# A change to a kernel

A Trainium2 kernel in Tile. Each change is traced through the code before it is run; then its result is given, and at the end why.

## The inputs

The reference program's inputs, by name, type and shape:

~~~text
x: float32 [4, 256, 256]
ctx_512: float32 [4, 64, 64]
g_xattn: float32 [4]
g_ffn: float32 [4]
L0_xattn_Wq: float32 [2048, 256]
L0_xattn_w_kc_q: float32 [16, 128, 192]
L0_xattn_w_kc_kv: float32 [16, 128, 64]
L0_xattn_W_qr: float32 [16, 192, 64]
L0_xattn_W_kr: float32 [16, 64, 64]
L0_xattn_Wo: float32 [256, 2048]
L0_ffn_gate_w: float32 [16, 256]
L0_ffn_gate_b: float32 [16]
L0_ffn_w1: float32 [16, 176, 256]
L0_ffn_b1: float32 [16, 176]
L0_ffn_w2: float32 [16, 256, 176]
L0_ffn_b2: float32 [16, 256]
L0_ffn_w3: float32 [16, 176, 256]
L0_ffn_b3: float32 [16, 176]
L0_ffn_ws1: float32 [352, 256]
L0_ffn_bs1: float32 [352]
L0_ffn_ws2: float32 [256, 352]
L0_ffn_bs2: float32 [256]
L0_ffn_ws3: float32 [352, 256]
L0_ffn_bs3: float32 [352]
L1_xattn_Wq: float32 [2048, 256]
L1_xattn_w_kc_q: float32 [16, 128, 192]
L1_xattn_w_kc_kv: float32 [16, 128, 64]
L1_xattn_W_qr: float32 [16, 192, 64]
L1_xattn_W_kr: float32 [16, 64, 64]
L1_xattn_Wo: float32 [256, 2048]
L1_ffn_w1: float32 [1024, 256]
L1_ffn_b1: float32 [1024]
L1_ffn_w2: float32 [256, 1024]
L1_ffn_b2: float32 [256]
L2_xattn_Wq: float32 [256, 256]
L2_xattn_Wkv_expand: float32 [512, 64]
L2_xattn_Wout: float32 [256, 256]
L2_ffn_weight: float32 [256, 256]
L2_ffn_bias: float32 [256]
L3_xattn_Wq: float32 [256, 256]
L3_xattn_Wkv_expand: float32 [512, 64]
L3_xattn_Wout: float32 [256, 256]
L3_ffn_gate_w: float32 [256, 8]
L3_ffn_w_gate_up: float32 [8, 256, 1024]
L3_ffn_w_down: float32 [8, 512, 256]
L3_ffn_shared_gate_up: float32 [256, 1024]
L3_ffn_shared_down: float32 [512, 256]
~~~

## The kernel

This version passes the check below. Parts that the changes do not touch are left out, as marked.

~~~python
from contextlib import ExitStack
from itertools import zip_longest
import numpy as np
import concourse.bass as bass
import concourse.tile as tile
from concourse import mybir
from concourse.masks import make_identity
from concourse._compat import with_exitstack
F32 = mybir.dt.float32
BF16 = mybir.dt.bfloat16
F16 = mybir.dt.float16
I32 = mybir.dt.int32
# ... lines 13 to 16 left out
P = 128
B, S, D = 4, 256, 256
T = B * S
NT = T // P
TH = 512
NG = T // TH
TPG = TH // P
L, DC = 64, 64
NH, DK, CQ, CQH, R = 16, 128, 192, 96, 64
NP = NH // 2
NQ = NH // 4
EPS = 1e-5
NEG = -1e30
LOWEST = -3e38
# ... lines 31 to 37 stand in the diff
def _blocks(experts, keep):
    return (T * keep + experts * (P - 1)) // P
NB0, NB3 = _blocks(E0, K0), _blocks(E3, K3)
SURE0, SURE3 = 55, 20
HOT0 = 3
W0U = 4 * F0
# ... lines 44 to 54 stand in the diff
    nc = tc.nc
    const = ctx.enter_context(tc.tile_pool(name="const", bufs=1))
    sb = ctx.enter_context(tc.tile_pool(name="sb", bufs=2))
    dram = ctx.enter_context(tc.tile_pool(name="dram", bufs=1, space=bass.MemoryType.DRAM))
    psum = ctx.enter_context(tc.tile_pool(name="psum", bufs=2, space=bass.MemoryType.PSUM))
    def ps_mm():
        return psum.tile([P, 512], F32, tag="mm", name="mm", bufs=4)
    def ps_wide():
        return psum.tile([P, 2, 512], F32, tag="wide", name="wide", bufs=2)
    def t4(shape, name, dtype=F32):
        return sb.tile(shape, dtype, tag="t4", name=name, bufs=6)
    def region(tag, cols, name):
        return sb.tile([P, cols], F32, tag=tag, name=name, bufs=1)
    class Carver:
        def __init__(self, *regions):
            self.left = list(regions)
        def __call__(self, shape, dtype=F32):
            n = int(np.prod(shape[1:]))
            words = n if dtype in (F32, I32) else (n + 1) // 2
            i = next(i for i, r in enumerate(self.left) if r.shape[1] >= words)
            cut = self.left[i][: shape[0], :words]
            self.left[i] = self.left[i][:, words:]
            if dtype != F32:
                cut = cut.bitcast(dtype)[:, :n]
            if len(shape) == 3:
                return cut.rearrange("p (a b) -> p a b", a=shape[1])
            if len(shape) == 4:
                return cut.rearrange("p (a b c) -> p a b c", a=shape[1], b=shape[2])
            return cut
    def small(shape, name, bufs=3, dtype=F32):
# ... lines 85 to 93 stand in the diff
    stream = const.tile([P, NT, D], F32, tag="x", name="x")
    x = [stream[:, t, :] for t in range(NT)]
    big = const.tile([P, BIG], F32, tag="big", name="big")
    def load_x(t, engine):
        engine.dma_start(out=x[t], in_=a["x"][t * P : (t + 1) * P, :])
    for t in range(TPG):
        load_x(t, nc.scalar if t % 2 else nc.sync)
    ident = const.tile([P, P], F32, tag="ident", name="ident")
    make_identity(nc, ident)
    ones = const.tile([P, P], F32, tag="ones", name="ones")
    nc.gpsimd.memset(ones, 1.0)
    eps = const.tile([P, 1], F32, tag="eps", name="eps")
    nc.gpsimd.memset(eps, EPS)
    def output_bias(name, src):
        c = const.tile([P, D], F32, tag="b2", name=name)
        nc.gpsimd.dma_start(out=c[: src.shape[0]], in_=src)
        return c
    fixed = const.tile([P, FIXED], F32, tag="fixed", name="fixed")
    fixed16 = const.tile([P, FIXED16], F16, tag="fixed16", name="fixed16")
    left, left16 = [fixed], [fixed16]
    def take(n, pieces=left):
        cut, pieces[0] = pieces[0][:, :n], pieces[0][:, n:]
        return cut
    ropek = take(2 * DC).rearrange("p (k d) -> p k d", k=2)
    gates = take(8)
    gate0 = take(2 * E0).rearrange("p (c e) -> p c e", c=2)
    gate0_b = take(E0)
    b1_1 = take(8)
    gate3 = take(2 * E3).rearrange("p (c e) -> p c e", c=2)
    which = take(4)
    block = take(NB0)
    full = take(8)
# ... lines 126 to 133 stand in the diff
    upto = take(E0 * E0, left16).rearrange("p (e f) -> p e f", e=E0)
    ones16 = const.tile([P, P], F16, tag="ones16", name="ones16")
# ... lines 136 to 142 stand in the diff
    def whole(src, parts=P):
        def load(w):
            nc.sync.dma_start(out=w[:parts, : src.shape[1]], in_=src)
        return load
    def halves(src, n):
# ... lines 148 to 153 left out
    def head_attention(layer, quant):
        def load(w):
            nc.sync.dma_start(out=w[:, :1024], in_=a[f"L{layer}_q_out"])
            nc.sync.dma_start(out=w[:DC, 1024:1536], in_=a[f"L{layer}_kv"])
            if quant:
                nc.sync.dma_start(
                    out=w[:, 1536:2048].rearrange("p (c d) -> p c d", c=2),
                    in_=a["L2_weight"].rearrange("(c p) d -> p c d", p=P),
# ... lines 162 to 168 stand in the diff
    loads += [(f"L1_wo{i}", whole(a["L1_wo"][i])) for i in range(2)]
    loads += [(f"L1_w{i}", whole(a[f"L1_w{i}"])) for i in (1, 2)]
    loads += [("L2", head_attention(2, True)), ("L3", head_attention(3, False))]
    loads += [("L3_sgu", halves(a["L3_shared_gate_up"], 2)), ("L3_sd", halves(a["L3_shared_down"], 4))]
    loaded: dict = {}
    at = [0, 0]
    def issue(upto=C_SLOTS):
        while at[0] < len(loads) and at[0] - at[1] < upto:
            name, load = loads[at[0]]
            w = sb.tile([P, 2048], F32, tag="C", name=f"w_{name}", bufs=C_SLOTS)
            load(w)
            loaded[name] = w
            at[0] += 1
    def used(name):
        del loaded[name]
        at[1] += 1
# ... lines 185 to 191 stand in the diff
            )
    def load_experts3(lo, hi, after=None):
        for e in range(lo, hi):
            w = big[:, e * W3 : (e + 1) * W3]
            for name, at, n in (("w_gate_up", 0, 2), ("w_down", 4 * F3, 4)):
                src = a[f"L3_{name}"][e]
                ld = nc.sync.dma_start(
                    out=w[:, at : at + n * src.shape[1]].rearrange("p (c f) -> p c f", c=n),
                    in_=src.rearrange("(c p) f -> p c f", p=P),
                )
                if after is not None:
                    tc.add_manual_dep(
# ... lines 204 to 206 left out
                        reason="not beside the sums' loads",
                    )
    w_att = big[:, :HALF]
# ... lines 210 to 215 left out
    for t in range(TPG, NT):
# ... lines 217 to 219 left out
    nc.sync.dma_start(out=w_kv0, in_=a["L0_kv"])
    issue()
    nc.sync.dma_start(out=w_o0, in_=a["L0_wo"])
    nc.sync.dma_start(out=fixed, in_=a["fixed"])
    nc.sync.dma_start(out=fixed16, in_=a["fixed16"])
# ... lines 225 to 232 stand in the diff
        rot = work[:, B * P : B * (P + DC)].rearrange("p (b d) -> p b d", b=B)
        nc.gpsimd.memset(bd_v, 0.0)
        hd = DC // 2
        cos_k = ropek[:, 0:1, :].to_broadcast([P, B, DC])
        nc.vector.tensor_tensor(kvr, ctx2, cos_k, ALU.mult)
        for lo, hi in ((0, hd), (hd, 0)):
            sin_k = ropek[:, 1:2, lo : lo + hd].to_broadcast([P, B, hd])
            nc.vector.tensor_tensor(rot[:, :, lo : lo + hd], ctx2[:, :, hi : hi + hd], sin_k, ALU.mult)
        nc.vector.tensor_tensor(kvr, kvr, rot, ALU.add)
        yield
        for j in range(2):
            rows = slice(j * L, (j + 1) * L)
            nc.vector.tensor_copy(bd_v[rows, :, j * DC : (j + 1) * DC], kvr[rows])
        yield
        ps = ps_mm()
        for b in range(B):
            nc.tensor.transpose(ps[:, b * P : (b + 1) * P], bd_v[:, b, :], ident)
        nc.scalar.copy(bd_k.rearrange("p b l -> p (b l)"), ps)
        yield
        ps = ps_mm()
        for b in range(B):
            nc.tensor.transpose(ps[:DC, b * P : (b + 1) * P], ctx2[:, b, :], ident)
        nc.scalar.copy(ctxT.rearrange("d b j l -> d (b j l)"), ps[:DC, :])
        yield
        bias_t = sb.tile([P, 512], F32, tag="low", name="bias_t", bufs=1)[:96, : 2 * F0]
# ... lines 258 to 264 stand in the diff
        yield
        nc.vector.tensor_copy(bias_0, bias_t)
        for rows in (slice(32, 64), slice(64, 96), slice(64, 96)):
            nc.vector.tensor_tensor(bias_t[rows], bias_t[rows], bias_0[rows], ALU.subtract)
            nc.vector.tensor_copy(bias_0[rows], bias_t[rows])
            yield
        zeros = t4([P, 1024], "zeros")
        nc.gpsimd.memset(zeros, 0.0)
        for half in range(2):
            zeroed(sums0[1][half * TH : (half + 1) * TH], zeros)
        for sums in (*sums0, *sums3):
            zeroed(sums[T:], zeros)
        yield
    sums0 = [dram.tile([T + P, D], F32, tag=f"sums0{i}", name=f"sums0{i}") for i in range(2)]
    sums3 = [dram.tile([T + P, D], F32, tag="sums3", name="sums3")]
    def zeroed(rows, zeros):
        nc.sync.dma_start(out=rows.rearrange("(p r) d -> p (r d)", p=P), in_=zeros[:, : rows.shape[0] * D // P])
# ... lines 282 to 287 left out
    def layernorm(g, scalar=False):
        mv = small([P, TPG, 2], "mv")
        for i in range(TPG):
            st = small([P, 6], "st")
# ... lines 292 to 296 left out
        xn = []
# ... lines 298 to 301 left out
            n = sb.tile([P, D], F32, tag="xn", name="xn", bufs=6)
# ... lines 303 to 311 left out
    def transposed(tiles, dtype=F32):
        xT = sb.tile([P, 2, TH], dtype, tag="xT", name="xT", bufs=2)
# ... lines 314 to 319 left out
    def normalised():
        out = []
        for g in range(NG):
            xn = layernorm(g)
            out.append((transposed(xn), xn))
        return out
    def mm2(ps, w, xT):
        for c in range(2):
            nc.tensor.matmul(ps, w(c), xT[:, c, :], start=(c == 0), stop=(c == 1))
# ... lines 329 to 353 left out
    def gated_add(t, ps, gate):
        nc.vector.scalar_tensor_tensor(x[t], ps, gate, x[t], ALU.mult, ALU.add)
    def in_flight(scores, attend, gate, beside=iter(())):
# ... lines 357 to 487 left out
    def latent_attend(qcT, wvo, gate, swapped=False, beside=iter(())):
# ... lines 489 to 530 left out
    def attention0(gate):
        xT = [transposed(layernorm(0))]
# ... lines 533 to 603 left out
        for n in range(6 * NQ + 2):
# ... lines 605 to 607 left out
            if f < NQ:
# ... lines 609 to 611 left out
                if m % 3 == 1 and f >= NQ - 2:
                    next(output)
            if wide is None:
# ... lines 615 to 621 left out
            if n >= 6:
                next(later, None)
        tanh = nc.scalar.activation(tg, gates, AF.Tanh)
        tc.add_manual_dep(
            tanh.ins,
            last[-1].ins.name,
            mybir.DependencyInfo(mybir.DependencyClass.NoSync, mybir.DependencyReason.SCHED_ONLY),
# ... lines 629 to 638 stand in the diff
        for h8 in range(2):
            w_kcT = loaded[f"L1_qk{h8}"][:CQH].rearrange("q (h s k) -> q h s k", h=NP, s=2)
            ps = ps_mm()
            for i in range(4):
# ... lines 643 to 652 left out
            used(f"L1_qk{h8}")
            yield
        used("L1_qr")
        w_kr = loaded["L1_kv"][:, NH * DC : NH * DC + NP * DC].rearrange("r (i d) -> r i d", i=NP)
        folded = t4([DK, NP, 2, DC], "folded")
# ... lines 658 to 664 left out
        for j, ps in enumerate(pss):
            evacuate(folded[:, :, j, :], ps.rearrange("k (i d) -> k i d", i=NP))
        folded = folded.rearrange("k i j d -> k (i j) d")
# ... lines 668 to 688 left out
    def attention1(gate):
# ... lines 690 to 692 left out
        def queries(g):
            xn = layernorm(g)
            yield
            xT = transposed(xn)
# ... lines 697 to 702 left out
        for _ in queries(0):
            pass
        latent_attend(qcT, wvo, gate, beside=zip_longest(queries(1), ternary))
        for _ in ternary:
            pass
    def keys_values(layer, kbd, vbd):
        kept[layer] = kbd, vbd = (
            kbd.rearrange("p (h b i l) -> p h b i l", h=2, b=B, i=4),
            vbd.rearrange("p (b r j d) -> p b r j d", b=B, r=NP, j=2),
        )
# ... lines 713 to 744 left out
    def attention23(layer, gate, beside):
# ... lines 746 to 750 left out
        def queries(g):
            xn = layernorm(g, layer == 3)
            yield
            xT = transposed(xn)
# ... lines 755 to 761 left out
        for _ in queries(0):
# ... lines 763 to 815 left out
            cT = sb.tile([P, 2 * P], F32, tag="xn", name="ctxTok", bufs=6)
# ... lines 817 to 823 left out
        in_flight(scores, attend, gate, zip_longest(queries(1), beside))
        if layer == 3:
            used("L3")
    def beside2(keys):
        for i in range(NT + 3):
            if i == NT + 1:
                kept["rounded"] = rounded(0)
            next(keys, None)
            yield
    def keyed(layer, gate):
        beside = iter(())
        if layer == 2:
            values = region("wqk", 2048, "values")
            for _ in keys_values(2, region("weff", 2048, "kbd2"), values[:, :1024]):
                pass
            beside = beside2(keys_values(3, region("wvo", 2048, "kbd3"), values[:, 1024:]))
# ... lines 840 to 846 stand in the diff
            for c in range(2):
                nc.tensor.matmul(
                    lg[:, t * n : (t + 1) * n], xT[g][:, c, i * P : (i + 1) * P], w[:, c, :], start=(c == 0), stop=(c == 1)
                )
        probs = cut([P, NT, n])
        softmax_inplace(probs, lg[:, : NT * n].rearrange("p (t e) -> p t e", e=n))
        yield
        m = n + 8 - keep
        ranked = cut([P, NT, m])
        nc.vector.memset(ranked[:, :, n:], LOWEST)
        if bias is None:
            nc.vector.tensor_copy(ranked[:, :, :n], probs)
        else:
            nc.vector.tensor_tensor(
                ranked[:, :, :n], probs, bias.unsqueeze(1).to_broadcast([P, NT, n]), ALU.add
            )
        top = cut([P, NT, 8])
        for t in range(NT):
            nc.vector.max(top[:, t, :], ranked[:, t, :n])
        nc.vector.memset(top[:, :, keep:], LOWEST)
        taken = cut([P, NT, m])
        for t in range(NT):
            nc.vector.match_replace(
                out=taken[:, t, :], in_to_replace=top[:, t, :], in_values=ranked[:, t, :], imm_value=TAKEN
            )
# ... lines 872 to 892 stand in the diff
            nc.gpsimd.memset(o[:, :, :8], 0.0)
        nc.vector.tensor_copy(order[0][:, :, 8:], mask)
        m16 = cut([P, NT + 1, n], F16)
        nc.vector.memset(m16[:, NT, :], 0.0)
        nc.vector.tensor_copy(m16[:, :NT, :], mask)
        ps = ps_mm()
        pos_ps = ps[:, : (NT + 1) * n].rearrange("p (t e) -> p t e", e=n)
        nc.tensor.matmul(pos_ps, before, m16, start=True, stop=False)
        for j in range(1, NT + 1):
            nc.tensor.matmul(pos_ps[:, j:, :], ones16, m16[:, : NT + 1 - j, :], start=False, stop=(j == NT))
        step, at = 1, 0
        while step < n:
            a_, b_ = order[at], order[1 - at]
            nc.vector.tensor_tensor(b_[:, :, 8:], a_[:, :, 8:], a_[:, :, 8 - step : 8 - step + n], ALU.add)
            step, at = 2 * step, 1 - at
        rank = cut([P, NT, n])
        nc.vector.tensor_tensor(rank, order[at][:, :, 8:], mask, ALU.mult)
        yield
        pos = cut([P, NT + 1, n])
# ... lines 912 to 948 left out
        ps = ps_mm()
# ... lines 950 to 978 left out
        nc.vector.tensor_tensor(
            passed,
            block[:, :nb].unsqueeze(2).to_broadcast([P, nb, n]),
            ends.unsqueeze(1).to_broadcast([P, nb, n]),
            ALU.is_ge,
        )
        nc.vector.tensor_reduce(expert, passed, AX.X, ALU.add)
        nc.vector.tensor_scalar(expert, expert, n - 1.0, None, ALU.min)
        nc.vector.tensor_scalar(offset, expert[0:1], float(stride), None, ALU.mult)
        return gather, scatter, expert, offset, used_blocks
    def stored(normal, layer, n):
        xd = dram.tile([T, D + n], F32, tag=f"xd{layer}", name=f"xd{layer}")
        for g, xn in enumerate(normal):
            for i, n in enumerate(xn):
                t = g * TPG + i
                nc.sync.dma_start(out=tiled(xd, layer)[:, t, :D], in_=n)
        return xd
    def with_weights(xd, layer, gated):
        nc.sync.dma_start(out=tiled(xd, layer)[:, :, D:], in_=gated)
    class Experts:
        def __init__(self, route, xd, n, nb, stride, width, chunk, sums, w, bias, hTs, between, rows, hot, room):
# ... lines 1000 to 1005 stand in the diff
            self.held: list = []
            self.hits: dict = {}
            self.ring = [sb.tile([P, 4, D], F32, tag="xT", name="ring", bufs=2) for _ in range(2)]
            self.weight: dict = {}
            self.xs: dict = {}
            self.at: dict = {}
            self.st: dict = {}
        def fetch(self, b):
            tag, bufs = ("xn", 6) if b < self.sure else ("low", 1)
            xs = sb.tile([P, 272 if b < self.sure else 512], F32, tag=tag, name="xs", bufs=bufs)[:, : D + self.experts]
            nc.gpsimd.indirect_dma_start(
# ... lines 1017 to 1019 left out
                in_offset=bass.IndirectOffsetOnAxis(ap=self.gather[:, b : b + 1].bitcast(U32), axis=0),
            )
            self.xs[b] = xs
        def turn(self, b):
            st = t4([P, 1024], "blk")
            ps = ps_mm()
            for c in range(2):
                nc.tensor.transpose(ps[:, c * P : (c + 1) * P], self.xs[b][:, c * P : (c + 1) * P], ident)
            copied = nc.vector.tensor_copy(st[:, :D], ps[:, :D])
            if b < self.sure and b % 8 == 0:
                n = min(8, self.sure - b)
                self.near = small([1, 8], "near", 2, I32)
                behind(nc.vector.tensor_copy(self.near[:, :n], self.offset[0:1, b : b + n]), copied)
# ... lines 1033 to 1039 stand in the diff
                self.expert[:, b : b + 1],
                self.xs.pop(b)[:, D:],
                ALU.is_equal,
                ALU.mult,
                accum_out=w,
            )
            self.st[b] = st
            self.at[b] = nc.tensor.value_load(
                offset, min_val=0, max_val=self.stride * (self.w.shape[1] // self.stride - 1)
            )
        def up(self, b):
            st, r, n = self.st[b], self.at[b], self.width
            ps = ps_wide()
            s = st[:, D : D + n]
            if self.bias is not None:
                nc.tensor.matmul(
                    ps[:, 0, : 2 * n], self.bias[1][:, b : b + 1].to_broadcast([96, P]), self.bias[0], start=True, stop=False
                )
                for c in range(2):
                    nc.tensor.matmul(
                        ps[:, 0, : 2 * n],
                        st[:, c * P : (c + 1) * P],
                        self.w[:, bass.ds(r + c * 2 * n, 2 * n)],
                        start=False,
                        stop=(c == 1),
                    )
                gate, lin = ps[:, 0, :n], ps[:, 0, n : 2 * n]
            else:
                for c in range(2):
                    for k in range(2):
                        nc.tensor.matmul(
                            ps[:, k, :n],
                            st[:, c * P : (c + 1) * P],
                            self.w[:, bass.ds(r + (2 * c + k) * n, n)],
                            start=(c == 0),
                            stop=(c == 1),
                        )
                gate, lin = ps[:, 0, :n], ps[:, 1, :n]
            nc.scalar.activation(s, gate, AF.Silu)
            self.weighted = nc.vector.scalar_tensor_tensor(s, lin, self.weight.pop(b), s, ALU.mult, ALU.mult)
# ... lines 1080 to 1098 stand in the diff
            y = self.ring[b // 4 % 2][:, b % 4, :]
            if b % 2:
                nc.vector.tensor_copy(y, ps[:, :D])
            else:
                nc.scalar.copy(y, ps[:, :D])
            if b in self.hits:
                self.held.append((self.hits.pop(b), y))
                return
            nc.gpsimd.indirect_dma_start(
                out=self.sums[b % len(self.sums)],
                out_offset=bass.IndirectOffsetOnAxis(ap=self.scatter[:, b : b + 1].bitcast(U32), axis=0),
                in_=y,
                in_offset=None,
                compute_op=ALU.add,
            )
        def hit(self, b, room, after=None):
            base, step = self.rows
            row, at = small([P, 1], "row"), small([P, NT], "at")
            copied = nc.vector.tensor_copy(row, self.scatter[:, b : b + 1])
# ... lines 1118 to 1129 left out
        def add(self, held):
            for t in range(0, NT, 2):
                ps = ps_mm()
                for u in (t, t + 1):
                    for i, (hits, y) in enumerate(held):
                        h = next(h[:, u - v, :] for h, v in hits if v <= u < v + h.shape[1])
                        at = (u - t) * D
# ... lines 1137 to 1139 left out
        def run(self, sure, collect=None):
# ... lines 1141 to 1145 left out
            used = nc.values_load(self.used, min_val=0, max_val=self.nb)
# ... lines 1147 to 1152 left out
        def blocks(self, first, last, between, ahead):
            for i in range(first, last + 2):
# ... lines 1155 to 1165 left out
                if i >= first + 2:
                    self.down(i - 2)
# ... lines 1168 to 1175 left out
    def in_three(n, first, second, third):
        for i in range(n + 2):
            for k, f in enumerate((first, second, third)):
                if 0 <= i - k < n:
                    f(i - k)
    def ffn0(gate):
        normal = normalised()
        xT = [xt for xt, _ in normal]
        xd = stored([xn for _, xn in normal], 0, E0)
        work, places = big[:, X0W : BIG - 400], Carver(big[:, BIG - 400 :])
# ... lines 1186 to 1258 stand in the diff
            groups = [slice(g * TPG, (g + 1) * TPG) for g in range(NG)]
            for g in range(NG):
                nc.sync.dma_start(out=stream[:, groups[g], :], in_=tiled(sums0[0], 0)[:, groups[g], :])
            for g in range(NG):
                nc.sync.dma_start(out=more[g], in_=tiled(sums0[1], 0)[:, groups[g], :])
            for t in range(0, NT, 2):
                two, its = slice(t, t + 2), slice(t % TPG, t % TPG + 2)
                added.append(
                    nc.vector.tensor_tensor(stream[:, two, :], stream[:, two, :], more[t // TPG][:, its, :], ALU.add)
                )
        def room(b):
            i = b - SURE0 + HOT0
            if i < 2:
                if not hits:
                    hits.append(region("wqk", 2048, "hits"))
                return [(hits[0][:, i * 1024 : (i + 1) * 1024].rearrange("p (t q) -> p t q", t=NT), 0)]
            most = sb.tile([P, 768], F32, tag="hits", name="hits", bufs=1)
            rest = sb.tile([P, 512], F32, tag="low", name="hits", bufs=1)[:, :D]
            return [(h.rearrange("p (t q) -> p t q", q=P), t) for h, t in ((most, 0), (rest, 6))]
        rows = block[:, :NT], float(NT)
        moe = Experts(
            placing, xd, E0, NB0, W0, F0, FC0, sums0, big[:, : E0 * W0], (bias_0, choice), hTs, between, rows, HOT0, room
        )
        moe.run(SURE0, collect)
        kept["fold1"] = ended[0]
        load_experts3(0, EARLY3, added[-1])
    def ffn3(gate):
        normal = normalised()
        xT = [xt for xt, _ in normal]
        xd = stored([xn for _, xn in normal], 3, E3)
# ... lines 1289 to 1295 stand in the diff
        next(steps)
# ... lines 1297 to 1329 stand in the diff
        used("L3_sd")
        keep_rows(sums3[0], 3)
        hidden = region("wvo", 2048, "hidden3")
        def hTs(st, b):
            return hidden[:, (b % 4) * 512 : (b % 4 + 1) * 512]
        moe = Experts(route[0], xd, E3, NB3, W3, F3, P, sums3, big, None, hTs, lambda i: None, None, 0, None)
        moe.run(SURE3)
    def ternary(k):
        return loaded[f"L1_w{k}"][:, :1024].bitcast(BF16)
    def three_terms(terms, v, rest, scalar):
        nc.scalar.copy(terms[0], v)
        nc.vector.tensor_tensor(rest, v, terms[0], ALU.subtract)
        (nc.scalar.copy if scalar else nc.vector.tensor_copy)(terms[1], rest)
        nc.vector.tensor_tensor(terms[2], rest, terms[1], ALU.subtract)
    def ternary1():
        n = D * 1024
        sums = small([P, 2], "sums", 1)
# ... lines 1347 to 1359 left out
        ps = ps_mm()
# ... lines 1361 to 1374 left out
    def ffn1(gate):
        b2_1 = output_bias("b2_1", a["L1_b2"].partition_broadcast(P))
        w1 = ternary(1).rearrange("p (c f) -> p c f", c=2)
        w2 = ternary(2).rearrange("p (f o) -> p f o", f=8)
        hidden = big[:, HIDDEN:].bitcast(BF16).rearrange("p (g k f t) -> p g k f t", g=NG, k=3, f=8)
        def inputs(g):
            two = sb.tile([P, 2, 2, TH], BF16, tag="xT", name="xT", bufs=2)
            more = t4([P, 1024], "more")
            third = more[:, :512].bitcast(BF16).rearrange("p (c t) -> p c t", c=2)
            xn = layernorm(g)
# ... lines 1385 to 1394 left out
        xT = [inputs(0)]
        def up(g):
            for f2 in range(4):
                if g == 0 and f2 == 1:
                    xT.append(inputs(1))
                h = t4([P, 2, TH], "h")
                for j in range(2):
                    f = 2 * f2 + j
                    ps = ps_mm()
                    for k, term in enumerate(xT[g]):
                        for c in range(2):
                            nc.tensor.matmul(
                                ps,
                                w1[:, c, f * P : (f + 1) * P],
                                term[:, c, :],
                                start=(k == 0 and c == 0),
                                stop=(k == 2 and c == 1),
                            )
                    nc.scalar.activation(h[:, j, :], ps, AF.Gelu, bias=b1_1[:, f : f + 1])
                three_terms([hidden[:, g, k, 2 * f2 : 2 * f2 + 2, :] for k in range(3)], h, h, f2 % 2 == 1)
            return hidden[:, g]
        def down(g, terms):
            for i in range(TPG):
                ps = ps_mm()
                for f in range(8):
                    for k in range(3):
                        nc.tensor.matmul(
                            ps[:, :D],
                            terms[:, k, f, i * P : (i + 1) * P],
                            w2[:, f, :],
                            start=(f == 0 and k == 0),
                            stop=(f == 7 and k == 2),
                        )
                y = sb.tile([P, D], F32, tag="xn", name="y", bufs=6)
                nc.vector.tensor_tensor(y, ps[:, :D], b2_1, ALU.add)
                gated_add(g * TPG + i, y, gate)
# ... lines 1431 to 1449 left out
        kept_2 = sb.tile([P, 768], F32, tag="hits", name="kept_2", bufs=1)
        wqT = kept_2[:, :512].rearrange("p (d o) -> p d o", d=2)
        ps = ps_mm()
# ... lines 1453 to 1462 left out
    def rounded(g):
        xn = layernorm(g, True)
# ... lines 1465 to 1488 left out
    steps = [
# ... lines 1490 to 1503 left out
    for i in range(4):
        rows = slice(i * T // 4, (i + 1) * T // 4)
        to, of = (v[rows].rearrange("(p r) d -> p (r d)", r=4) for v in (out, sums3[0]))
# ... lines 1507 to 1512 left out
    return np.repeat(np.sin(f), 2, axis=-1), np.repeat(np.cos(f), 2, axis=-1)
def _halves(w):
    return w.reshape(2, P, -1).transpose(1, 0, 2).reshape(P, -1)
def _layout(i):
# ... lines 1517 to 1528 left out
    for n in (0, 1):
        w = {k: i[f"L{n}_xattn_{k}"] for k in ("Wq", "w_kc_q", "w_kc_kv", "W_qr", "W_kr", "Wo")}
        if n == 0:
            w["W_qr"], w["w_kc_q"] = w["W_qr"][:, order], w["w_kc_q"][:, :, order]
            heads = [[h for h in range(NH) if h % 4 // 2 == up] for up in range(2)]
            rk = np.concatenate(
                [
                    np.concatenate([w[k][hs].transpose(2, 0, 1).reshape(R, -1) for k in ("W_qr", "W_kr")], axis=1)
# ... lines 1537 to 1539 left out
        kv = w["w_kc_kv"].transpose(1, 0, 2).reshape(DK, -1)
        wo = w["Wo"].T.reshape(NH, DK, D).transpose(1, 0, 2).reshape(DK, -1)
        if n == 0:
            a["L0_rk"], a["L0_kv"], a["L0_wo"] = rk, kv, wo
            wq = w["Wq"].reshape(NQ, 4, DK, D).transpose(0, 2, 1, 3).reshape(NQ, DK, -1)
            kc = w["w_kc_q"].reshape(NQ, 4, DK, CQ).transpose(0, 2, 1, 3).reshape(NQ, DK, -1)
            a["L0_qk"] = np.concatenate([wq, kc], axis=2)
        else:
            a["L1_qr"] = w["W_qr"].reshape(NH, 2, CQH, R).transpose(2, 1, 0, 3).reshape(CQH, -1)
            kr = w["W_kr"].reshape(NP, 2, DC, R).transpose(1, 3, 0, 2).reshape(2 * R, -1)
            a["L1_kv"] = np.concatenate([kv, kr], axis=1)
            a["L1_wo"] = wo.reshape(DK, 2, -1).transpose(1, 0, 2)
            qk = w["w_kc_q"].reshape(NH, DK, 2, CQH).transpose(3, 0, 2, 1).reshape(CQH, 2, -1)
# ... lines 1553 to 1569 stand in the diff
    for n in (2, 3):
        a[f"L{n}_q_out"] = np.concatenate(
            [_halves(i[f"L{n}_xattn_Wq"].T), _halves(i[f"L{n}_xattn_Wout"].T)], axis=1
        )
        a[f"L{n}_kv"] = i[f"L{n}_xattn_Wkv_expand"].T
    a["L2_weight"] = i["L2_ffn_weight"]
    a["L2_bias"] = i["L2_ffn_bias"]
    for k in ("w_gate_up", "w_down", "shared_gate_up", "shared_down"):
        a[f"L3_{k}"] = i[f"L3_ffn_{k}"]
    a["fixed"], a["fixed16"] = _fixed(i, ropek)
# ... lines 1580 to 1585 stand in the diff
        _halves(i["L0_ffn_gate_w"].T),
        i["L0_ffn_gate_b"],
        i["L1_ffn_b1"].reshape(8, P).T,
        _halves(i["L3_ffn_gate_w"]),
        row // 16 % 4 == np.arange(4),
        np.arange(NB0),
        P * np.arange(8),
        NT * row + np.arange(NT) + 1,
# ... lines 1594 to 1601 stand in the diff
        np.arange(NB0),
        row < np.arange(P),
        np.tril(np.ones((E0, E0))).reshape(-1),
    ]
    def beside(parts, dtype):
        parts = [p.reshape(P, -1) if p.ndim > 1 else np.tile(p, (P, 1)) for p in parts]
        return np.concatenate(parts, axis=1).astype(dtype)
    return beside(wide, np.float32), beside(narrow, np.float16)
def kernel(**inputs):
    import concourse.bacc as bacc
    from concourse.bass_utils import run_bass_kernel_spmd
# ... lines 1613 to 1615 left out
    aps = {
        k[3:]: nc.dram_tensor(k, v.shape, mybir.dt.from_np(v.dtype), kind="ExternalInput").ap()
# ... lines 1618 to 1624 left out
~~~

## The check

Each version is built for the chip and then run in the instruction-level simulator with its race detector on. The run must end, and the outputs must be finite and agree with the reference within bounds. A version can fail by a data race, a semaphore race, a deadlock, NaN or inf, wrong values, a read of memory that it has not written, or a refusal by the build. The simulator fills memory that was never written with NaN and refuses most reads of bytes that still belong to an earlier tile. Tile gives a tile its slot at its first write; tiles of one tag take their slots in the order in which the code first writes them, while other ready work may be reordered; a deadlock over slots is found when the kernel is built. The race detector takes semaphore waits and drains, with what follows from them, as order. Queue order serves between TensorE's matmuls and transposes, except in the row-tile case below; on another engine it does not order a compute instruction's write after an earlier compute instruction's read, whatever the distance. It also counts as data races, when nothing orders them, two engines on one PSUM bank and 32-partition quadrant, reads included; two matmuls from different row tiles of one tiling mode into one bank and quadrant; and two Pool instructions in which different Q7 cores both read or both write the same 16 partitions, the cores being counted from each operand's start partition. A wait on an engine's compute instruction covers its earlier compute instructions. Most reads of SBUF or PSUM bytes last written under another tensor's name are refused, padding included.

## Change 1, to the kernel above

~~~diff
--- before.py
+++ after.py
@@ -31,7 +31,8 @@
 TAKEN = 3e38
 ROUND = 12582912.0
 E0, F0, FC0 = 16, 176, 88
-X0 = E0 + 2
+HS = 2 * F0
+HS0 = [(f, min(P, HS - f)) for f in range(0, HS, P)]
 K0 = 6
 E3, F3 = 8, 512
 K3 = 2
@@ -44,11 +45,12 @@
 W0, W3 = W0U + 2 * D, 4 * F3 + 4 * D
 BIG = E3 * W3
 X0W = E0 * W0
+S13 = 12 * W0
 HALF = 16384
 EARLY3 = 4
 HIDDEN = EARLY3 * W3
 C_SLOTS = 3
-FIXED = 2 * DC + 8 + 2 * E0 + E0 + 8 + 2 * E3 + 4 + NB0 + 8 + 2 * NT + 1 + L + 2 + 1
+FIXED = 2 * DC + 8 + 2 * E0 + E0 + 8 + 2 * E3 + 4 + NB0 + 8 + 2 * NT + 1 + L + 1 + 2 * len(HS0)
 FIXED16 = P + NB0 + P + E0 * E0
 @with_exitstack
 def tile_flamingo(ctx: ExitStack, tc: tile.TileContext, a: dict, out: bass.AP):
@@ -85,9 +87,10 @@
         return sb.tile(shape, dtype, tag=name, name=name, bufs=bufs)
     kept: dict = {}
     copies = [0]
+    busy = [False]
     def evacuate(dst, src):
         copies[0] += 1
-        if copies[0] % 2:
+        if copies[0] % 2 or busy[0]:
             nc.scalar.copy(dst, src)
         else:
             nc.vector.tensor_copy(dst, src)
@@ -126,8 +129,8 @@
     number0, number3 = take(NT), take(NT)
     expert_of = take(1)[:96]
     causal = take(L)
-    shared_32 = take(2)[:96]
     spare = take(1)
+    shared_b = take(2 * len(HS0)).rearrange("p (k f) -> p k f", k=2)
     place = take(P, left16)
     block16 = take(NB0, left16)
     before = take(P, left16)
@@ -136,7 +139,6 @@
     causal16 = const.tile([P, L], BF16, tag="causal16", name="causal16")
     ident16 = const.tile([P, P], BF16, tag="ident16", name="ident16")
     bias_0 = const.tile([96, 2 * F0], BF16, tag="bias_0", name="bias_0")
-    shared_is = const.tile([96, 2], BF16, tag="shared_is", name="shared_is")
     bd_k = const.tile([P, B, P], F32, tag="bd_k", name="bd_k")
     ctxT = const.tile([DC, B, 2, L], F32, tag="ctxT", name="ctxT")
     tg = const.tile([P, 8], F32, tag="tg", name="tg")
@@ -162,7 +164,6 @@
                 )
         return load
     loads = [(f"L0_qk{i}", whole(a["L0_qk"][i])) for i in range(NQ)]
-    loads += [("L0_s13", whole(a["L0_s13"])), ("L0_s2", whole(a["L0_s2"], FC0))]
     loads += [("L1_qr", whole(a["L1_qr"], CQH)), ("L1_kv", whole(a["L1_kv"]))]
     for n, parts in (("qk", CQH), ("wq", P)):
         loads += [(f"L1_{n}{i}", whole(a[f"L1_{n}"][i], parts)) for i in range(2)]
@@ -185,7 +186,7 @@
         issue()
     def load_experts0(lo, hi):
         w = big[:, lo * W0 : hi * W0].rearrange("p (e n) -> p e n", n=W0)
-        for name, parts, at, n in (("w13", P, 0, W0U), ("w2", FC0, W0U, 2 * D)):
+        for name, parts, at, n in (("w13", P, 0, W0U), ("w2", FC0 + 1, W0U, 2 * D)):
             nc.sync.dma_start(
                 out=w[:parts, :, at : at + n],
                 in_=a[f"L0_{name}"][:, lo * n : hi * n].rearrange("p (e n) -> p e n", n=n),
@@ -225,8 +226,6 @@
     context = sb.tile([P, 512], F32, tag="low", name="context", bufs=1)
     ctx2, kvr = (context[:, i * B * DC : (i + 1) * B * DC].rearrange("p (b d) -> p b d", b=B) for i in range(2))
     nc.sync.dma_start(out=ctx2.rearrange("p b d -> p (b d)"), in_=a["ctx"])
-    b2_0 = const.tile([P, D], F32, tag="b2", name="b2_0")[:X0]
-    nc.sync.dma_start(out=b2_0, in_=a["L0_b2"])
     def prepare():
         work = t4([P, 1024], "work")
         bd_v = work[:, : B * P].rearrange("p (b l) -> p b l", b=B)
@@ -258,7 +257,6 @@
         nc.sync.dma_start(out=bias_t, in_=a["L0_b13"])
         nc.vector.tensor_copy(causal16, causal)
         nc.vector.tensor_copy(ident16, ident)
-        nc.vector.tensor_copy(shared_is, shared_32)
         nc.vector.memset(ones16, 1.0)
         yield
         yield
@@ -629,10 +627,14 @@
             reason="its table is that of the exponentials",
         )
         wvo = at_once(output)
-        for e in (0, 4, 8):
+        load_experts0(0, 4)
+        s2 = kept["s2"] = sb.tile([P, 768], F32, tag="hits", name="s2", bufs=1)
+        nc.sync.dma_start(out=s2[: HS0[-1][1] + 1], in_=a["L0_s2"])
+        nc.sync.dma_start(out=big[:, S13 : S13 + 4 * HS], in_=a["L0_s13"])
+        for e in (4, 8):
             load_experts0(e, e + 4)
         latent_attend(qcT, wvo, gate, swapped=True)
-        load_experts0(12, 16)
+        load_experts0(14, 16)
     def fold1():
         w_qr = loaded["L1_qr"][:CQH].rearrange("q (s h r) -> q s h r", s=2, h=NH)
         inner = t4([P, NP, DK], "inner")
@@ -840,7 +842,7 @@
         attention23(layer, gate, beside)
         for _ in beside:
             pass
-    def chosen(xT, w, n, keep, bias, gate, extra, cut):
+    def chosen(xT, w, n, keep, bias, gate, cut):
         lg = ps_mm()
         for t in range(NT):
             g, i = divmod(t, TPG)
@@ -872,21 +874,17 @@
         yield
         mask = cut([P, NT, n])
         nc.vector.tensor_tensor(mask, taken[:, :, :n], ranked[:, :, :n], ALU.not_equal)
-        cw = sb.tile([P, NT, X0], F32, tag="cw", name="cw", bufs=1)[:, :, : n + extra]
-        if extra:
-            nc.gpsimd.memset(cw[:, :, n:], 1.0)
-        nc.vector.tensor_tensor(cw[:, :, :n], mask, probs, ALU.mult)
+        cw = cut([P, NT, n])
+        nc.vector.tensor_tensor(cw, mask, probs, ALU.mult)
         if bias is None:
             total = small([P, NT], "total", 1)
             nc.vector.tensor_reduce(total, top[:, :, :keep], AX.X, ALU.add)
             nc.vector.reciprocal(total, total)
-            nc.vector.tensor_tensor(
-                cw[:, :, :n], cw[:, :, :n], total.unsqueeze(2).to_broadcast([P, NT, n]), ALU.mult
-            )
+            nc.vector.tensor_tensor(cw, cw, total.unsqueeze(2).to_broadcast([P, NT, n]), ALU.mult)
         gated = cut([P, NT, n])
-        nc.vector.tensor_scalar(gated, cw[:, :, :n], gate, None, ALU.mult)
+        nc.vector.tensor_scalar(gated, cw, gate, None, ALU.mult)
         yield
-        return cw, gated, mask
+        return gated, mask
     def placed(mask, n, keep, nb, stride, number, cut, keeping):
         order = [cut([P, NT, 8 + n]) for _ in range(2)]
         for o in order:
@@ -1000,6 +998,7 @@
             self.gather, self.scatter, self.expert, self.offset, self.used = route
             self.xd, self.experts, self.nb, self.stride = xd, n, nb, stride
             self.width, self.chunk, self.n = width, chunk, width // chunk
+            self.extra = 0 if bias is None else 1
             self.sums, self.w, self.bias, self.hTs = sums, w, bias, hTs
             self.between = between
             self.rows, self.hot, self.room = rows, hot, room
@@ -1033,7 +1032,8 @@
             offset = self.near[:, b % 8 : b % 8 + 1] if b < self.sure else self.offset[0:1, b : b + 1]
             n = self.experts
             own = small([P, E0], "own")
-            w = self.weight[b] = small([P, 1], "weight", 4)
+            at = D + self.width
+            w = self.weight[b] = st[:, at : at + 1]
             nc.vector.scalar_tensor_tensor(
                 own[:, :n],
                 block[:, :n],
@@ -1080,19 +1080,21 @@
         def turn_hidden(self, b):
             st, f = self.st[b], self.chunk
             ps = ps_mm()
+            k = f + self.extra
             for j in range(self.n):
-                nc.tensor.transpose(ps[:f, j * P : (j + 1) * P], st[:, D + j * f : D + (j + 1) * f], ident)
+                nc.tensor.transpose(ps[:k, j * P : (j + 1) * P], st[:, D + j * f : D + j * f + k], ident)
             hT = self.hTs(st, b)
-            nc.scalar.copy(hT, ps[:f, : self.n * P])
+            nc.scalar.copy(hT, ps[:k, : self.n * P])
             self.st[b] = st, hT
         def down(self, b):
             (st, hT), r = self.st.pop(b), self.at.pop(b) + 4 * self.width
             ps = ps_mm()
             for j in range(self.n):
+                k = self.chunk + (self.extra if j == self.n - 1 else 0)
                 nc.tensor.matmul(
                     ps[:, :D],
-                    hT[:, j * P : (j + 1) * P],
-                    self.w[: self.chunk, bass.ds(r + j * D, D)],
+                    hT[:k, j * P : (j + 1) * P],
+                    self.w[:k, bass.ds(r + j * D, D)],
                     start=(j == 0),
                     stop=(j == self.n - 1),
                 )
@@ -1186,73 +1188,72 @@
         cut = Carver(work)
         route: list = []
         def routing():
-            cw, gated, mask = yield from chosen(xT, gate0, E0, K0, gate0_b, gate, 2, cut)
-            route.append(cw)
+            gated, mask = yield from chosen(xT, gate0, E0, K0, gate0_b, gate, cut)
             with_weights(xd, 0, gated)
             route.append((yield from placed(mask, E0, K0, NB0, W0, number0, cut, places)))
         steps = routing()
         next(steps)
-        s13 = loaded["L0_s13"][:, : 2 * W0U].rearrange("p (j c n) -> p j c n", j=2, c=2)
-        s2 = loaded["L0_s2"][:FC0, :1024].rearrange("p (j f o) -> p j f o", j=2, f=2)
+        fold = fold1()
+        ended = []
+        def folded():
+            if ended:
+                return
+            busy[0] = True
+            try:
+                next(fold)
+            except StopIteration as end:
+                ended.append(end.value)
+            busy[0] = False
+        s13 = big[:, S13 : S13 + 4 * HS].rearrange("p (k c n) -> p k c n", k=2, c=2)
+        s2 = kept.pop("s2").rearrange("p (f o) -> p f o", f=len(HS0))
         held: dict = {}
-        def up(t):
+        def up(g, f):
+            at, n = HS0[f]
+            ps = ps_wide()
+            for k in range(2):
+                mm2(ps[:n, k, :], lambda c: s13[:, k, c, at : at + n], xT[g])
+            if f % 2 == 0:
+                held[g, f // 2] = t4([P, 2, TH], "shared")
+            h = held[g, f // 2][:, f % 2, :]
+            nc.scalar.activation(h[:n], ps[:n, 0, :], AF.Silu, bias=shared_b[:n, 0, f : f + 1])
+            nc.vector.scalar_tensor_tensor(h[:n], ps[:n, 1, :], shared_b[:n, 1, f : f + 1], h[:n], ALU.add, ALU.mult)
+            if f == len(HS0) - 1:
+                nc.gpsimd.memset(h[n : n + 1], 1.0)
+        def down(t):
             g, i = divmod(t, TPG)
-            ps = ps_wide()
-            for j in range(2):
+            ps = ps_mm()
+            for f, (_, n) in enumerate(HS0):
+                n += f == len(HS0) - 1
                 nc.tensor.matmul(
-                    ps[:, j, : 2 * F0], shared_is[:, j : j + 1].to_broadcast([96, P]), bias_0, start=True, stop=False
-                )
-            for c in range(2):
-                for j in range(2):
-                    nc.tensor.matmul(
-                        ps[:, j, : 2 * F0], xT[g][:, c, i * P : (i + 1) * P], s13[:, j, c, :], start=False, stop=(c == 1)
-                    )
-            st = t4([P, 1024], "shared")
-            s = st[:, : 2 * F0].rearrange("p (j f) -> p j f", j=2)
-            nc.scalar.activation(s, ps[:, :, :F0], AF.Silu)
-            nc.vector.tensor_tensor(s, ps[:, :, F0 : 2 * F0], s, ALU.mult)
-            held[t] = st
+                    ps[:, :D],
+                    held[g, f // 2][:n, f % 2, i * P : (i + 1) * P],
+                    s2[:n, f, :],
+                    start=(f == 0),
+                    stop=(f == len(HS0) - 1),
+                )
+            gated_add(t, ps[:, :D], gate)
+        units = [(up, 0, f) for f in range(3)] + [(up, 1, 0)]
+        for t in range(TPG):
+            units += [(down, t)] + ([(up, 1, t + 1)] if t < 2 else [])
+        units += [(down, t) for t in range(TPG, NT)]
+        for i, (unit, *of) in enumerate(units):
+            unit(*of)
+            if unit is up and of == [1, 2]:
+                load_experts0(12, 14)
             next(steps, None)
-        def turn(t):
-            ps = ps_mm()
-            for j in range(4):
-                nc.tensor.transpose(ps[:FC0, j * P : (j + 1) * P], held[t][:, j * FC0 : (j + 1) * FC0], ident)
-            nc.scalar.copy(held[t][:FC0, 512:], ps[:FC0])
-            next(steps, None)
-        def down(t):
-            hT = held.pop(t)[:FC0, 512:]
-            ps = ps_mm()
-            for j in range(4):
-                nc.tensor.matmul(
-                    ps[:, :D], hT[:, j * P : (j + 1) * P], s2[:, j // 2, j % 2, :], start=(j == 0), stop=False
-                )
-            pt = ps_mm()
-            nc.tensor.transpose(pt[:X0, :P], route[0][:, t, :], ident)
-            cwT = sb.tile([P, D], F32, tag="xn", name="cwT", bufs=6)[:X0, :P]
-            nc.scalar.copy(cwT, pt[:X0, :P])
-            nc.tensor.matmul(ps[:, :D], cwT, b2_0, start=False, stop=True)
-            gated_add(t, ps[:, :D], gate)
-        in_three(NT, up, turn, down)
+            if i >= 2:
+                folded()
         for _ in steps:
             pass
         keep_rows(sums0[0], 0)
-        placing = route[1]
+        placing = route[0]
         expert = placing[2]
         choice = places([96, NB0], BF16)
         nc.vector.tensor_scalar(choice, expert[:96], expert_of, None, ALU.is_equal)
         def hTs(st, b):
-            return st[:FC0, 432:688]
-        fold = fold1()
-        ended = []
+            return st[: FC0 + 1, 440:696]
         def between(i):
-            if i == 3:
-                used("L0_s13")
-                used("L0_s2")
-            if i > 4 and i % 4 == 1 and not ended:
-                try:
-                    next(fold)
-                except StopIteration as end:
-                    ended.append(end.value)
+            folded()
         added, hits = [], []
         def collect():
             more = [t4([P, TPG, D], "more") for _ in range(NG)]
@@ -1289,7 +1290,7 @@
         cut = Carver(*(region(tag, 2048, "scratch3") for tag in ("weff", "wqk")))
         route: list = []
         def routing():
-            _, gated, mask = yield from chosen(xT, gate3, E3, K3, None, gate, 0, cut)
+            gated, mask = yield from chosen(xT, gate3, E3, K3, None, gate, cut)
             with_weights(xd, 3, gated)
             route.append((yield from placed(mask, E3, K3, NB3, W3, number3, cut, cut)))
         steps = routing()
@@ -1297,33 +1298,34 @@
         gu = loaded["L3_sgu"].rearrange("p (c k n) -> p c k n", c=2, k=2)
         dn = loaded["L3_sd"][:, :1024].rearrange("p (f o) -> p f o", f=4)
         held: dict = {}
-        def up(t):
+        def up(g, f):
+            ps = ps_wide()
+            for k in range(2):
+                mm2(ps[:, k, :], lambda c: gu[:, c, k, f * P : (f + 1) * P], xT[g])
+            if f % 2 == 0:
+                held[g, f // 2] = t4([P, 2, TH], "shared")
+            h = held[g, f // 2][:, f % 2, :]
+            nc.scalar.activation(h, ps[:, 0, :], AF.Silu)
+            nc.vector.tensor_tensor(h, ps[:, 1, :], h, ALU.mult)
+        def down(t):
             g, i = divmod(t, TPG)
-            ps = ps_wide()
-            for c in range(2):
-                for k in range(2):
-                    nc.tensor.matmul(
-                        ps[:, k, :], xT[g][:, c, i * P : (i + 1) * P], gu[:, c, k, :], start=(c == 0), stop=(c == 1)
-                    )
-            st = t4([P, 1024], "shared")
-            s = st[:, :F3]
-            nc.scalar.activation(s, ps[:, 0, :], AF.Silu)
-            nc.vector.tensor_tensor(s, ps[:, 1, :], s, ALU.mult)
-            held[t] = st
+            ps = ps_mm()
+            for f in range(4):
+                nc.tensor.matmul(
+                    ps[:, :D],
+                    held[g, f // 2][:, f % 2, i * P : (i + 1) * P],
+                    dn[:, f, :],
+                    start=(f == 0),
+                    stop=(f == 3),
+                )
+            gated_add(t, ps[:, :D], gate)
+        units = [(up, 0, f) for f in range(4)] + [(up, 1, 0)]
+        for t in range(TPG):
+            units += [(down, t)] + ([(up, 1, t + 1)] if t < 3 else [])
+        units += [(down, t) for t in range(TPG, NT)]
+        for unit, *of in units:
+            unit(*of)
             next(steps, None)
-        def turn(t):
-            ps = ps_mm()
-            for j in range(4):
-                nc.tensor.transpose(ps[:, j * P : (j + 1) * P], held[t][:, j * P : (j + 1) * P], ident)
-            nc.scalar.copy(held[t][:, 512:], ps)
-            next(steps, None)
-        def down(t):
-            hT = held.pop(t)[:, 512:]
-            ps = ps_mm()
-            for j in range(4):
-                nc.tensor.matmul(ps[:, :D], hT[:, j * P : (j + 1) * P], dn[:, j, :], start=(j == 0), stop=(j == 3))
-            gated_add(t, ps[:, :D], gate)
-        in_three(NT, up, turn, down)
         for _ in steps:
             pass
         used("L3_sgu")
@@ -1553,17 +1555,17 @@
             a["L1_qk"] = qk.transpose(1, 0, 2)
             a["L1_wq"] = w["Wq"].reshape(NH, DK, D).transpose(1, 0, 2).reshape(DK, 2, -1).transpose(1, 0, 2)
     f = {k: i[f"L0_ffn_{k}"] for k in ("w1", "b1", "w2", "b2", "w3", "b3", "ws1", "bs1", "ws2", "bs2", "ws3", "bs3")}
-    w1 = np.concatenate([f["w1"], f["ws1"].reshape(2, F0, D)])
-    w3 = np.concatenate([f["w3"], f["ws3"].reshape(2, F0, D)])
-    w2 = np.concatenate([f["w2"], f["ws2"].reshape(D, 2, F0).transpose(1, 0, 2)])
-    w13 = np.concatenate([w1, w3], axis=1).reshape(X0, 2 * F0, 2, P).transpose(3, 0, 2, 1)
-    w2 = w2.reshape(X0, D, 2, FC0).transpose(3, 0, 2, 1)
-    a["L0_w13"], a["L0_s13"] = w13[:, :E0].reshape(P, -1), w13[:, E0:].reshape(P, -1)
-    a["L0_w2"], a["L0_s2"] = w2[:, :E0].reshape(FC0, -1), w2[:, E0:].reshape(FC0, -1)
-    b1 = np.concatenate([f["b1"], f["bs1"].reshape(2, F0)])
-    b3 = np.concatenate([f["b3"], f["bs3"].reshape(2, F0)])
-    a["L0_b13"] = np.tile(np.pad(np.concatenate([b1, b3], axis=1), ((0, 32 - X0), (0, 0))), (3, 1))
-    a["L0_b2"] = np.concatenate([f["b2"], f["bs2"][None], np.zeros((1, D), f["b2"].dtype)])
+    w1, w3, w2 = f["w1"], f["w3"], f["w2"]
+    w13 = np.concatenate([w1, w3], axis=1).reshape(E0, 2 * F0, 2, P).transpose(3, 0, 2, 1)
+    a["L0_w13"] = w13.reshape(P, -1)
+    w2 = w2.reshape(E0, D, 2, FC0).transpose(3, 0, 2, 1)
+    row = np.stack([np.zeros_like(f["b2"]), f["b2"]], axis=1)[None]
+    a["L0_w2"] = np.concatenate([w2, row]).reshape(FC0 + 1, -1)
+    a["L0_s13"] = np.concatenate([_halves(f[k].T) for k in ("ws1", "ws3")], axis=1)
+    n = len(HS0) * P
+    ws2 = np.pad(np.concatenate([f["ws2"].T, f["bs2"][None]]), ((0, n - HS - 1), (0, 0)))
+    a["L0_s2"] = ws2.reshape(len(HS0), P, D).transpose(1, 0, 2).reshape(P, -1)[: HS0[-1][1] + 1]
+    a["L0_b13"] = np.tile(np.pad(np.concatenate([f["b1"], f["b3"]], axis=1), ((0, 32 - E0), (0, 0))), (3, 1))
     a["L1_w1"] = _halves(i["L1_ffn_w1"].T)
     a["L1_w2"] = i["L1_ffn_w2"].T.reshape(8, P, D).transpose(1, 0, 2).reshape(P, -1)
     a["L1_b2"] = i["L1_ffn_b2"]
@@ -1580,6 +1582,7 @@
     return {k: np.ascontiguousarray(v) for k, v in a.items()}
 def _fixed(i, ropek):
     row = np.arange(P)[:, None]
+    n = len(HS0)
     wide = [
         ropek,
         np.concatenate([i["g_xattn"], i["g_ffn"]]),
@@ -1594,8 +1597,8 @@
         row + P * np.arange(NT) + 1,
         row % 32,
         np.where(row >= np.arange(L), 0.0, NEG),
-        row % 32 == E0 + np.arange(2),
         T + row + 1,
+        *[np.pad(i[f"L0_ffn_{k}"], (0, n * P - HS)).reshape(n, P).T for k in ("bs1", "bs3")],
     ]
     narrow = [
         np.arange(P),
~~~

### Trace

1. Hunks in order.
- Constants: `X0` goes; `HS` = 352, `HS0` = [(0,128),(128,128),(256,96)], `S13` = 12·W0 with W0 = 704+512 = 1216, so 14592. `FIXED` loses 2 and gains 6.
- `busy` forces `evacuate` onto ScalarE.
- `take`: `shared_32` goes, `shared_b` (6 words) follows `spare`.
- `shared_is` and `b2_0` (tag "b2") removed.
- `L0_s13`, `L0_s2` leave the "C" ring.
- `load_experts0`: w2 loads 89 rows.
- attention0: new `s2` tile (tag "hits", bufs=1, 97 rows loaded); `L0_s13` goes into `big[:, 14592:16000]`; the late load becomes experts 14 to 16.
- `chosen`: `cw` comes from `cut`, two values returned.
- `Experts`: `extra`; the weight moves into `st[:, D+width]`; the transposes and the last down matmul use k = chunk+extra.
- ffn0: `fold1` starts early; shared expert computed transposed; `memset` of a ones row; `load_experts0(12, 14)`; `hTs` moves to columns 440:696.
- ffn3: same transposed shared expert.
- `_layout`, `_fixed`: new arrays.

2. `FIXED`. The tail L+1+6 matches `causal`, `spare`, `shared_b`. `_fixed` appends `T+row+1`, then bs1 and bs3, each padded to 384 and shaped [128,3], so k=0 is bs1 and k=1 is bs3. Host and device orders agree.

3. `L0_s2` layout. ws2.T gives 352 rows, bs2 is row 352, padding brings 384. After the reshape, chunk 2 row 96 is index 352, the bias. The slice `[: HS0[-1][1] + 1]` keeps 97 partitions of all three chunks, shape [97, 768]. Chunk 0 needs hidden rows 0 to 127 and chunk 1 rows 128 to 255; rows 97 to 127 of each are cut off on the host. The DMA writes `s2[:97]` only.

4. Does anything read `s2` above partition 96? In `down(t)`: `for f, (_, n) in enumerate(HS0)`, `n += f == len(HS0) - 1`.
- f=0: n=128, rhs `s2[:128, 0, :]`.
- f=1: n=128, rhs `s2[:128, 1, :]`.
- f=2: n=97, rhs `s2[:97, 2, :]`.

Trips f=0 and f=1 read partitions 97 to 127, columns 0:512. The only printed writer of the `s2` tile is the 97-row `dma_start`; `kept.pop("s2")` merely rearranges it. The other printed "hits" tiles are `most` in `room` and `kept_2`, which belong to the experts phase of ffn0 and to layer 2, both later. Whichever tile held the slot, these 31 partitions were never written under the name `s2`. The first `down(0)`, unit 4, reads them on every schedule. This is a read of unwritten memory.

5. What runs before unit 4? Units 0 to 3 are `up(0,0)`, `up(0,1)`, `up(0,2)`, `up(1,0)`. `up(0,2)` has n=96: matmuls into `ps[:96, k, :]`, one bank per k with start on c=0. ScalarE reads bank 0 and writes `h[:96]`; VectorE reads bank 1 and `h`, so it waits on the activation. One PSUM input, pointer scalar and `h` both start at partition 0: legal. `nc.gpsimd.memset(h[96:97], 1.0)` targets SBUF, starts at partition 96, a quadrant start, and touches one Q7 core. The lhsT `held[...][:97]` at f=2 is fully written; at f=0,1 `h[:128]` is fully written. The left side is sound, the fault sits in `s2` alone.

6. Does `s13` collide in `big`? It occupies 14592 to 14592+1408 = 16000, inside `w_att = big[:, :HALF]` (16384) and inside experts 12 (14592:15808) and 13 (15808:17024). The load comes after `wvo = at_once(output)`, the same point where experts 0 to 12 (up to 14592) load. Tile tracks write-after-read on `big`, so the DMA waits for earlier readers. The carve of `w_att` and the places of `qcT` and `wvo` are left out. The passing code held experts 12 to 16 until after `latent_attend`, so something in 14592:19456 may be live there; which part cannot be read off.

7. Is `s13` overwritten early? Unit order: up00, up01, up02, up10, down0, up11, down1, up12, down2, down3, down4 to down7. `load_experts0(12, 14)` follows `up(1,2)`, the last reader of `s13`, and the tracked dependency orders it. Experts 14 to 16 cover 17024:19456 = X0W, below `work`.

8. "t4" slots (bufs=6). Shared tiles: (0,0), (0,1), (1,0), (1,1), four live from unit 7 until `down(3)`. `fold1` starts at unit 2 with `inner`, and later `folded`. That makes six at most with both; any further `t4` tiles in `fold1`, or in the left-out routing lines, are not printed. During the experts, `blk` tiles take "t4" slots. A slot deadlock at build cannot be shown from the printed lines.

9. "C" ring. Without the two shared loads, `L1_qr`, `L1_kv` and `L1_qk0` fill the three slots once `L0_qk3` is used. `fold1` reads `loaded["L1_qr"]` at its first step, which is then present; `used("L1_qk0")` issues `L1_qk1`. The lookup succeeds.

10. "hits" slot. `s2` is released after `down(7)`; `most` is first written in the experts phase afterwards. No cycle arises there.

11. Expert weight column, layer 0. `at` = 256+176 = 432. Hidden is `st[:, 256:432]`. Transposes: j=0 reads 256:345, j=1 reads 344:433, which includes the weight as row 88. `down` uses k=88 at j=0 and 89 at j=1; host row 88 is zeros for chunk 0 and b2 for chunk 1, giving weight·b2. `hTs` at 440:696 clears column 432, and the copy writes `[:89]`. All operands are written first.

12. Layer 3: `at` = 768, extra = 0, inside the 1024-column `st`; `hTs` uses `hidden`. Shared units: four `t4` tiles, all 128 rows written, `dn[:, f, :]` fully loaded by `halves`. `up(1,3)` comes after `down(2)`, before `down(4)` needs it.

13. Removed blocks. `b2_0` leaves tag "b2" to `output_bias` alone. `used("L0_s13")` and `used("L0_s2")` go together with their loads, so `at[1]` stays balanced. `cw` now takes 128 more words of `work` (19456 to 24176 = 4720 words); the remaining carves are left out, and the total cannot be formed. `L0_b13` keeps 96 rows, with zeros past expert 15.

14. Weighing. The read of `s2[97:128]` at `down(0)`, f=0, is certain on every schedule and is printed in full. A build-time slot deadlock (step 8) or a `Carver` overflow (step 13) would come earlier, but these and a clash in `big` (step 6) rest on unseen lines. The simulator may surface the unwritten bytes as NaN rather than a refusal, but the stated rule on reading unwritten memory fits first. The forecast is failure by a read of unwritten memory in the shared down projection of ffn0.

Verdict before the run: it reads memory that it has not written, or goes out of bounds (chance of passing: 3 in 100).

### Result

The version read memory that it had not written, or went out of bounds.

~~~text
RuntimeError: Attempt to read data for sbuf tensor s2_911 (id: 116) accessed memory that's partially uninitialized
~~~

## Trying a fix

Steps 3 and 4 found this fault: `s2_911` is the `s2` tile, and its unwritten part is partitions 97 to 127. The host slice and the load must both supply all 128 rows; shortening the matmuls would lose hidden units.

~~~diff
--- before.py
+++ after.py
@@ -630,5 +630,5 @@
         load_experts0(0, 4)
         s2 = kept["s2"] = sb.tile([P, 768], F32, tag="hits", name="s2", bufs=1)
-        nc.sync.dma_start(out=s2[: HS0[-1][1] + 1], in_=a["L0_s2"])
+        nc.sync.dma_start(out=s2, in_=a["L0_s2"])
         nc.sync.dma_start(out=big[:, S13 : S13 + 4 * HS], in_=a["L0_s13"])
         for e in (4, 8):
@@ -1565,5 +1565,5 @@
     n = len(HS0) * P
     ws2 = np.pad(np.concatenate([f["ws2"].T, f["bs2"][None]]), ((0, n - HS - 1), (0, 0)))
-    a["L0_s2"] = ws2.reshape(len(HS0), P, D).transpose(1, 0, 2).reshape(P, -1)[: HS0[-1][1] + 1]
+    a["L0_s2"] = ws2.reshape(len(HS0), P, D).transpose(1, 0, 2).reshape(P, -1)
     a["L0_b13"] = np.tile(np.pad(np.concatenate([f["b1"], f["b3"]], axis=1), ((0, 32 - E0), (0, 0))), (3, 1))
     a["L1_w1"] = _halves(i["L1_ffn_w1"].T)
~~~

The host array becomes [128, 768], the shape of the tile, so the matmuls of chunks 0 and 1 read written weights. Rows 97 to 127 of chunk 2 hold padding zeros, and no matmul reads them. No tile, slot or column is added. The build reached the simulator, so a slot deadlock or a carving overflow is unlikely. What remains is a fault later in the run that the stop hid, such as a race or wrong values in the experts' new bias row. Chance of passing: 85 in 100.

The patched version passed the check.

The run confirms the cause and both hunks together; the patched version was not run on a chip. The patch cures the fault: `s2` now holds the missing rows of `ws2`. It adds no ordering and gives up no part of the change. Neither hunk was tested alone. The other load with a bias row needs no mending, because `load_experts0` takes `FC0 + 1` rows and `down` reads at most 89.

## Why change 1 failed

The rule is the check's: a version can fail by a read of memory that it has not written. The bounds come from the code. Before the change, `whole(a["L0_s2"], FC0)` loaded 88 rows, and the shared `down` read `s2` through `[:FC0]`, so the load and every read had one row count.

A chip would be harmed too, as the code settles: 62 of the 352 hidden rows would be multiplied by stale SBUF bytes instead of their weights (not run).

The trace in hindsight. Step 4 decided it, built on the 97-row slice of step 3, and both hold.

Steps 6, 8, 12 and 13 rested on left-out lines (the `big` carve, the tiles of `fold1`, `halves`, the `Carver` total). The patched version keeps all those lines and passes, which settles these doubts for the check. The message settles the point that step 14 left open, a refusal rather than NaN.

To carry over. When a weight tile is split into uneven chunks that share partitions, compare the partition count of its load and of the host slice with the largest `n` that any chunk's matmul reads, not with the last chunk's.
